# A change to a kernel

A Trainium2 kernel in raw Bass. Each change is traced through the code before it is run; then its result is given, and at the end why.

## The inputs

The reference program's inputs, by name, type and shape:

~~~text
x: float32 [4, 512, 128]
ctx_1024: float32 [4, 77, 128]
mask_1xSxS2_ff0: float32 [1, 512, 77]
L0_attn_wq: float32 [128, 128]
L0_attn_bq: float32 [128]
L0_attn_wk: float32 [128, 128]
L0_attn_bk: float32 [128]
L0_attn_wv: float32 [128, 128]
L0_attn_bv: float32 [128]
L0_attn_wo: float32 [128, 128]
L0_attn_bo: float32 [128]
L0_xattn_Wq: float32 [128, 128]
L0_xattn_bq: float32 [128]
L0_xattn_Wk: float32 [128, 128]
L0_xattn_bk: float32 [128]
L0_xattn_Wv: float32 [128, 128]
L0_xattn_bv: float32 [128]
L0_xattn_Wo: float32 [128, 128]
L0_xattn_bo: float32 [128]
L0_ffn_gate_w: float32 [128, 8]
L0_ffn_gate_b: float32 [8]
L0_ffn_w1: float32 [8, 128, 1024]
L0_ffn_b1: float32 [8, 1024]
L0_ffn_w2: float32 [8, 512, 128]
L0_ffn_b2: float32 [8, 128]
L1_attn_wq: float32 [128, 128]
L1_attn_bq: float32 [128]
L1_attn_wk: float32 [128, 128]
L1_attn_bk: float32 [128]
L1_attn_wv: float32 [128, 128]
L1_attn_bv: float32 [128]
L1_attn_wo: float32 [128, 128]
L1_attn_bo: float32 [128]
L1_xattn_kernel_q: float32 [128, 128]
L1_xattn_bias_q: float32 [128]
L1_xattn_kernel_k: float32 [128, 128]
L1_xattn_bias_k: float32 [128]
L1_xattn_kernel_v: float32 [128, 128]
L1_xattn_bias_v: float32 [128]
L1_ffn_w1: float32 [512, 128]
L1_ffn_conv_w: float32 [512, 1, 3]
L1_ffn_conv_b: float32 [512]
L1_ffn_w2: float32 [128, 512]
~~~

## The kernel

This version passes the check below. Parts that the changes do not touch are left out, as marked.

~~~python
from contextlib import ExitStack
import math
import numpy as np
import concourse.bass as bass
from concourse import mybir
from concourse.alu_op_type import AluOpType as ALU
ACT = mybir.ActivationFunctionType
AX = mybir.AxisListType
F32 = mybir.dt.float32
BF16 = mybir.dt.bfloat16
I32 = mybir.dt.int32
U32 = mybir.dt.uint32
P = 128
NB, S, D = 4, 512, 128
QT = S // P
NT = NB * QT
NH, HD = 16, 8
SC = 77
HG = 4
UNITS = NH // HG
UN = UNITS * NB
TERMS = 6
RUNS = 3
GR = 8
HR = HD * GR
SHIFT = 2
NE, FF = 8, 512
FC = FF // P
W_PIECES = NE + NE // 2
MT = 2 * NT + NE
CODED = 4
ROUND = 1.5 * 2 ** 23
VW = 32
EPS = 1e-5
FREE = 1
MASKED = -1e30
Q_RUNS = ((0, 3, 0, True), (3, 2, 1, True), (5, 1, 2, True))
K_RUNS = ((0, 3, 0, False), (3, 2, 0, False), (5, 1, 0, False))
def wait(e, sem, value):
    if isinstance(value, int) and value <= 0:
        return
    e.wait_ge(sem, value)
SLOT_DMAS = 2
TURNS = 3
class Attention:
    def __init__(self, name, ln, order, keys, causal):
        self.name, self.ln, self.order, self.keys, self.causal = name, ln, order, keys, causal
        self.kt = -(-keys // P)
        self.kp = min(keys, P)
        self.first = UN * order
        def item(q, n_q, h, n_h, n):
            return range(q, q + n_q), range(h, h + 2 * n_h - 1, 2), n
# ... lines 53 to 62 stand in the diff
        return kt * P if self.causal else 0
A0, X0, A1 = Attention("A0", 0, 0, S, True), Attention("X0", 1, 1, SC, False), Attention("A1", 3, 2, S, False)
ATTS = (A0, X0, A1)
STREAMS = (range(0, 2 * UN), range(2 * UN, 3 * UN))
def layer(g):
    return ATTS[g // UN]
def batch(g):
    return g % UN // UNITS
def last_of_stream(g):
    return (2 if g < 2 * UN else 3) * UN - 1
def chunk_at(g):
    return sum(layer(u).kt for u in range(g))
def maxima_beside(g, c):
    beside = [[], [], [], []]
    if g + 2 > last_of_stream(g):
        return beside
    items, kt = layer(g + 2).items, layer(g).kt
    left = list(range(len(items) * c // kt, len(items) * (c + 1) // kt))
    for i in range(4):
        if left and items[left[0]][1].start % 2 != i // 2:
            beside[i].append(left.pop(0))
    beside[3] += left
    return beside
def finished_in(g):
    u = g - (2 if layer(g) is X0 else 1)
    if g == X0.first:
        return None
    return u if u >= 0 and last_of_stream(u) == last_of_stream(g) else None
def beside_units():
    w = {(2, "a"): ("k", X0, 0), (3, "a"): ("v", X0, 0)}
    for b in range(NB - 1):
        w |= {(4 * b + 4, "c"): ("merge", A0, b), (4 * b + 5, "a"): ("proj", A0, b),
              (4 * b + 7, "b"): ("turn", X0, b), (4 * b + 7, "c"): ("q", X0, b)}
    w |= {(18, "a"): ("merge", A0, 3), (19, "a"): ("proj", A0, 3), (21, "a"): ("turn", X0, 3), (22, "a"): ("q", X0, 3)}
    for b, g in enumerate((23, 26, 30)):
        w |= {(g, "a"): ("merge", X0, b), (g + 1, "a"): ("proj", X0, b)}
    w |= {(32, "a"): ("q", A1, 2), (32, "c"): ("k", A1, 2), (33, "a"): ("v", A1, 2), (35, "b"): ("turn", A1, 3),
          (35, "c"): ("q", A1, 3), (36, "a"): ("k", A1, 3), (37, "c"): ("v", A1, 3)}
    for b in range(NB - 1):
        w |= {(36 + 4 * b, "c"): ("merge", A1, b), (37 + 4 * b, "a"): ("proj", A1, b)}
    return w
BESIDE = beside_units()
MOMENTS_IN = {5: (X0, 0), 9: (X0, 1), 13: (X0, 2), 19: (X0, 3), 33: (A1, 3)}
NORM_IN = {6: (X0, 0), 10: (X0, 1), 14: (X0, 2), 20: (X0, 3), 34: (A1, 3)}
SPLIT_IN = {3: (X0, 0, 1), 8: (X0, 0, 0), 12: (X0, 1, 0), 16: (X0, 2, 0), 23: (X0, 3, 0),
            33: (A1, 2, 0), 34: (A1, 2, 1), 36: (A1, 3, 0), 37: (A1, 3, 1)}
def split_number(a, b, z):
    if a is X0:
        return 2 * NB + (0 if z else 1 + b)
    return (0 if a is A0 else 3 * NB + 1) + 2 * b + z
def qf_read_by(a, b, z):
    if a is X0 or b == 0:
        return split_number(a, b, 0 if a is A1 else z)
    return split_number(a, b - 1, z) + 1
def stacked_by(a, b, z):
    if z == 0:
        return 16 * RUNS * (NB * a.order + b + 1)
    return 16 * RUNS * (b + 1 if a is A0 else NB + 1 if a is X0 else NB + 2 + b)
def build(nc, d, out):
    es = ExitStack()
    with es:
        def sb(name, shape, dt=F32):
            return es.enter_context(nc.sbuf_tensor(name, shape, dt))
        def ps(name, shape, dt=F32):
            return es.enter_context(nc.psum_tensor(name, shape, dt))
        def sem(name):
            return es.enter_context(nc.semaphore(name))
        s = {n: sem(f"att_{n}") for n in """up_in up_dve up_act part1 rest part2 part3 roped
            stacked_q stacked_k values neg_hi neg scores probs masked pv pv_out reciprocal biased""".split()}
        s["filled"] = [sem(f"filled{i}") for i in range(TURNS)]
        s["emptied"] = [sem(f"emptied{i}") for i in range(TURNS)]
        s["slot"] = [sem(f"slot{i}") for i in range(UNITS)]
        s["shifted"] = [sem(f"shifted{i}") for i in range(UNITS)]
        chunk0 = [chunk_at(g) for g in range(3 * UN + 1)]
        xs = sb("x_sb", [P, NT, D])
        stats = sb("stats", [P, QT, 6])
        mv = sb("mv", [P, QT, 2])
        var = sb("var", [P, QT])
        rstd = sb("rstd", [P, QT])
        mhalf = sb("mhalf", [P, QT])
        xn = sb("xn", [P, QT, D])
        xnT = sb("xnT", [P, 2, S])
# ... lines 145 to 152 stand in the diff
        vx = sb("vx", [P, NB, D])
        stk = sb("stk", [P, UNITS, 2, 2, S], BF16)
        fill = sb("fill", [P, 2, S], BF16)
        vsl = sb("vsl", [P, UNITS, QT, HG, VW])
        mx = sb("mx", [P, 2, 2, 2, QT])
        neg = sb("neg", [P, 2, 2, 2, 2, QT], BF16)
        negT = sb("negT", [8 * QT, 2, P], BF16)
        probs = sb("probs", [P, 2, HG, S])
        oT = sb("oT", [P, 2, S])
        rec = sb("rec", [P, QT, HG])
        otok = sb("otok", [P, 2, QT, D])
        okT = sb("okT", [P, S])
        wts = {}
        for a in ATTS:
            wts[a.name] = {k: sb(f"{a.name}_{k}", [P, D]) for k in ("wq", "wk", "wv", "wo")}
            wts[a.name] |= {k: sb(f"{a.name}_{k}", [P, 1]) for k in ("bq", "bk", "bv")}
            wts[a.name] |= {"bo": sb(f"{a.name}_bo", [P, D])}
        wsw = [sb(f"A0_w{k}_swapped", [P, D]) for k in "qk"]
        bsw = [sb(f"A0_b{k}_swapped", [P, 1]) for k in "qk"]
        cos_sin = sb("cos_sin", [P, 2, S])
        qf = cos_sin
        ctxT = sb("ctxT", [P, NB * SC])
        gate_w, gate_b = sb("gate_w", [P, NE]), sb("gate_b", [1, NE])
        w12 = sb("w12", [P, W_PIECES, 2 * FF])
        w1 = w12[:, 0:NE]
        w2 = w12[:, NE:W_PIECES].rearrange("p a n -> p (a n)").rearrange("p (e c n) -> p e c n", e=NE, c=FC)
        b1p, b2p = sb("b1p", [P, NE * 2 * FF], BF16), sb("b2p", [P, NE * D], BF16)
        BIAS = (NE * 2 * FF + NE * D + FF) // P
        bias_in, bias_part = sb("bias_in", [P, BIAS]), sb("bias_part", [P, 3, BIAS], BF16)
        onesb = sb("onesb", [P, P], BF16)
        before = sb("before", [P, P], BF16)
        iota_e = sb("iota_e", [P, NE])
        iota_t = sb("iota_t", [P, MT])
        xn_all = vraw
        lg = sb("lg", [P, QT, NE])
        top = sb("top", [P, QT, 8])
        top_at = sb("top_at", [P, QT, 8], U32)
        top_f = sb("top_f", [P, QT, 2])
        top_v = sb("top_v", [P, NT, 2])
        picked = sb("picked", [P, 2, NT, NE])
        routed = sb("routed", [P, NT, NE], BF16)
        small = {k: sb(f"moe_{k}", [P, NE]) for k in ("count", "tiles", "cum", "base")}
        routed_sum = sb("routed_sum", [P, NE], BF16)
        place = sb("place", [P, NT, NE])
        place_of = sb("place_of", [P, 2, NT, NE])
        place_f = sb("place_f", [P, 2, NT])
        place_u = sb("place_u", [P, 2, NT], U32)
        tile_le = sb("tile_le", [P, MT, NE])
        tile_f = sb("tile_f", [P, MT])
        tile_code, tile_e = sb("tile_code", [P, MT // CODED]), sb("tile_e", [P, MT // CODED], I32)
        gate = sb("gate", [P, 2, NT])
        gate_t = sb("gate_t", [P, 2, NT])
        zero = sb("zero", [P, D])
        dve_step = sb("dve_step", [1, 1])
        xw = {k: sb(f"X1_{k}", [P, D]) for k in ("wq", "wk", "wv")}
        xb_ = {k: sb(f"X1_{k}", [P, 1]) for k in ("bq", "bk")}
        x_bv = sb("X1_bv", [P, D])
        xmask = sb("xmask", [P, QT, SC])
        x_kT = sb("x_kT", [P, NB * SC])
        x_v = sb("x_v", [SC, NB, D])
        x_lg = sb("x_lg", [P, QT, SC])
        x_neg, x_sum, x_rec = sb("x_neg", [P, QT]), sb("x_sum", [P, QT]), sb("x_rec", [P, QT])
        f_w1, f_w2 = sb("f_w1", [P, FF]), sb("f_w2", [P, FC, D])
        f_w1c = sb("f_w1c", [P, 3, FF])
        f_w2q = sb("f_w2q", [P, FC, D], BF16)
        f_taps = sb("f_taps", [P, 3, FF])
        f_cb = sb("f_cb", [P, FF], BF16)
        f_abs, f_mean, f_inv = sb("f_abs", [P, 2]), sb("f_mean", [P, 2]), sb("f_inv", [P, 2])
        onesf = sb("onesf", [P, P])
        f_amax, f_scale, f_back = sb("f_amax", [P, QT]), sb("f_scale", [P, QT]), sb("f_back", [P, QT])
        f_xT = stk[:].rearrange("p u z h n -> p (u z h n)").bitcast(F32)[:, 0:NB * (S + 2)].rearrange("p (b n) -> p b n", b=NB)
# ... lines 224 to 227 left out
        bank_turn = [ps(f"bank_turn{i}", [P, S]) for i in range(TURNS)]
        bank_max, bank_misc = bank_turn[0:2], bank_turn[2]
        bank_st = [ps(f"bank_st{i}", [P, 2, S]) for i in range(2)]
        bank_pv = ps("bank_pv", [P, S])
        scr_xn = nc.dram_tensor("routed_tokens", [MT * P, D], F32).ap()
        scr_y = nc.dram_tensor("expert_outputs", [MT * P, D], F32).ap()
        scr = {a.name: nc.dram_tensor(f"stack_{a.name}", [2, NB, NH, HD, GR, S], BF16).ap() for a in ATTS}
# ... lines 235 to 239 left out
        s_const = sem("s_const")
# ... lines 241 to 256 left out
        def moments_dve(e, ln, b):
# ... lines 258 to 271 left out
            e.tensor_scalar(var[:], mv[:, :, 1], EPS, None, ALU.add).then_inc(s_var, 1)
# ... lines 273 to 293 left out
                normed(b + 1)
                moments_dve(e, ln, b + 2)
                second(b)
            first(NB - 2)
            normed(NB - 1)
            second(NB - 2)
            first(NB - 1)
            second(NB - 1)
        def norm_pool(e, ln, b):
            e.wait_ge(s_var, 4 * ln + b + 1)
            e.tensor_tensor(rstd[:], var[:], mhalf[:], ALU.pow).then_inc(s_rstd, 1)
        taken, away = [0], [0] * TURNS
        last_take = [-TURNS + i for i in range(TURNS)]
        OPEN = 10 ** 6
        def take_bank(e, key, i=None, out=0):
            if i is None:
                there = [k for k in range(TURNS) if away[k] <= taken[0]] or [k for k in range(TURNS) if away[k] < OPEN]
                i = min(there, key=lambda k: last_take[k])
            taken[0] += 1
            last_take[i], away[i] = taken[0], out if out == OPEN else taken[0] + out
            place_no[key] = (i, jobs[i])
            jobs[i] += 1
            wait(e, s["emptied"][i], place_no[key][1])
            return bank_turn[i]
        def close_bank(key, out):
            away[place_no[key][0]] = taken[0] + out
        def bank_of(key):
            return bank_turn[place_no[key][0]]
        def filled(key):
            i, n = place_no[key]
            return s["filled"][i], n + 1
        def emptied(key):
            i, n = place_no[key]
            return s["emptied"][i], n + 1
        def is_filled(key):
            return s["filled"][place_no[key][0]]
        def is_emptied(key):
            return s["emptied"][place_no[key][0]]
        def norm_pe(e, ln, b):
            n = 4 * ln + b
            e.wait_ge(s_xn, n + 1)
            bank = take_bank(e, ("normed", n), None if ln in (A0.ln, X0.ln, A1.ln) else 2, out=3)
            for j in range(QT):
                i = e.transpose(bank[:, j * P:(j + 1) * P], xn[:, j, :], ident[:])
            i.then_inc(is_filled(("normed", n)), 1)
            turned_at[n] = filled(("normed", n))
        def norm_act(e, ln, b):
            n = 4 * ln + b
            e.wait_ge(*filled(("normed", n)))
            if n > 1:
                e.wait_ge(*xnT_free[n - 2])
            e.copy(xnT[:, n % 2], bank_of(("normed", n))[:]).then_inc(is_emptied(("normed", n)), 1)
        def turned_x(e, ln, b):
            n = 4 * ln + b
            e.wait_ge(*emptied(("normed", n)))
            return xnT[:, n % 2]
        def between(e, norm, first, second):
            norm(0)
            for b in range(0, NB - 2):
                first(b)
                norm(b + 1)
                second(b)
            first(NB - 2)
            norm(NB - 1)
            second(NB - 2)
            first(NB - 1)
            second(NB - 1)
        def behind(e, norm, work):
            between(e, norm, work, lambda b: None)
        def heads(h):
# ... lines 364 to 371 stand in the diff
            if m == 0:
                e.wait_ge(s["slot"][slot], 16 * SLOT_DMAS * (g // UNITS + 1))
            bank = take_bank(e, (g, m))
            at = 0
            for qt in tiles:
                for h in hs:
                    j, pp = heads(h)
                    r = rows_of(j)
# ... lines 380 to 390 stand in the diff
            tiles, hs, keys = a.items[m]
            k = len(tiles) * len(hs)
            if m == 0:
# ... lines 394 to 399 stand in the diff
        def neg_pool(e, g):
            for m in range(len(layer(g).items) - TURNS, len(layer(g).items)):
                e.wait_ge(*emptied((g, m)))
            if g > 1:
                e.wait_ge(*filled(("turn", g - 2)))
            src = mx[:, g % 2].rearrange("p j h q -> p j (h q)")
            of = neg[:, g % 2].rearrange("p j c h q -> p j c (h q)")
            e.tensor_copy(of[:, :, 0], src).then_inc(s["neg_hi"], 1)
            e.wait_ge(s["neg_hi"], g + 1)
            e.tensor_tensor(of[:, :, 1], src, of[:, :, 0], ALU.subtract).then_inc(s["neg"], 1)
        def turn_pe(e, g):
            e.wait_ge(s["neg"], g + 1)
            bank = take_bank(e, ("turn", g))
            e.transpose(bank[:].bitcast(BF16)[0:8 * QT, 0:P], neg[:, g % 2].rearrange("p j c h q -> p (j c h q)"),
                        identb[:]).then_inc(is_filled(("turn", g)), 1)
        def turn_dve(e, g):
            e.wait_ge(*filled(("turn", g)))
            if g > 1:
                e.wait_ge(s["shifted"][(g - 2) % UNITS], 16 * ((g - 2) // UNITS + 1))
            e.tensor_copy(negT[:, g % 2, :], bank_of(("turn", g))[:].bitcast(BF16)[0:8 * QT, 0:P])\
                .then_inc(is_emptied(("turn", g)), 1)
        def shift_sp(e, g):
            e.wait_ge(*emptied(("turn", g)))
            e.dma_start(stk[TERMS:P:P // (2 * SHIFT), g % UNITS, 0].rearrange("r h n -> r (h n)"),
                        negT[:, g % 2, :]).then_inc(s["shifted"][g % UNITS], 16)
        def load_sp(e, g):
            a, slot, b = layer(g), g % UNITS, batch(g)
            if a is not A0:
                e.wait_ge(s_filled, 16 * (len(fills_of(X0)) + (len(fills_of(A1)) if a is A1 else 0)))
            e.wait_ge(s["stacked_q"], stacked_by(a, b, 0))
            e.wait_ge(s["stacked_k"], stacked_by(a, b, 1))
            if g >= UNITS:
                e.wait_ge(s["scores"], 2 * chunk0[g - UNITS + 1])
            hh = slice(slot * HG, (slot + 1) * HG)
            e.dma_start(stk[:, slot, 0], scr[a.name][0, b, hh].rearrange("(i j) d t n -> (j d t) i n", j=2))\
                .then_inc(s["slot"][slot], 16)
            if a is X0:
                e.dma_start(stk[:, slot, 1, :, 0:SC], scr_kx[hh, :, :, b, :].rearrange("(i j) d t n -> (j d t) i n", j=2))\
                    .then_inc(s["slot"][slot], 16)
            else:
                e.dma_start(stk[:, slot, 1], scr[a.name][1, b, hh].rearrange("(i j) d t n -> (j d t) i n", j=2))\
                    .then_inc(s["slot"][slot], 16)
        def values_pool(e, g):
            a, slot, b = layer(g), g % UNITS, batch(g)
            if g >= UNITS:
                e.wait_ge(s["pv"], chunk0[g - UNITS + 1])
            if a is X0:
                e.wait_ge(*emptied(("v", X0.ln, 0)))
                i = e.tensor_copy(vsl[0:SC, slot, 0, :, 0:HD],
                                  vx[0:SC, b, slot * HG * HD:(slot + 1) * HG * HD].rearrange("p (h d) -> p h d", h=HG))
            else:
                value_wait(e, a, b)
                i = e.tensor_copy(vsl[:, slot, :, :, 0:HD],
                                  vraw[:, QT * b:QT * (b + 1), slot * HG * HD:(slot + 1) * HG * HD]
                                  .rearrange("p t (h d) -> p t h d", h=HG))
            i.then_inc(s["values"], 1)
        def value_wait(e, a, b):
            if a is A0:
                e.wait_ge(s["up_act"], b + 1)
            elif b < 2:
                e.wait_ge(s["up_act"], NB + 3 * (b + 1))
            else:
                e.wait_ge(*emptied(("v", A1.ln, b)))
        def scores_pe(e, g, kt, i):
            a, slot, j, pp = layer(g), g % UNITS, i // 2, i % 2
            if kt == 0 and i == 0:
                e.wait_ge(s["shifted"][slot], 16 * (g // UNITS + 1))
            q0 = a.first_query(kt)
            if pp == 0:
                wait(e, s["probs"], 2 * (chunk0[g] + kt - 1) + j + 1)
            r = rows_of(j)
            mm = e.matmul(bank_st[j][0:a.kp, pp, 0:S - q0], stk[r, slot, 1, pp, kt * P:kt * P + a.kp],
                          stk[r, slot, 0, pp, q0:S], start=True, stop=True)
            if pp == 1:
                mm.then_inc(s["scores"], 1)
        def probs_of(g, kt):
            return (kt if layer(g).kt > 1 else g) % 2
        def exp_act(e, g, kt, j):
            a = layer(g)
            n = S - a.first_query(kt)
# ... lines 480 to 484 left out
        def mask_pool(e, g, kt, j):
# ... lines 486 to 488 left out
            e.affine_select(out=o, in_=o, compare_op=ALU.is_ge, fill=0.0, base=0, pattern=[[0, 2], [1, P]],
                            channel_multiplier=-1).then_inc(s["masked"], 1)
        def pv_pe(e, g, kt):
# ... lines 492 to 497 left out
            e.wait_ge(s["masked"] if a.causal else s["probs"], 2 * n + 2)
            for h in range(HG):
                mm = e.matmul(bank_pv[VW * h:VW * (h + 1), q0:S], vsl[0:a.kp, slot, kt, h, :],
                              probs[0:a.kp, probs_of(g, kt), h, 0:S - q0], start=(kt == 0), stop=(kt == a.kt - 1),
                              skip_group_check=True)
            mm.then_inc(s["pv"], 1)
# ... lines 504 to 516 left out
        def finish_dve(e, g):
# ... lines 518 to 521 left out
            src = bank_of(("finish", g))[:].rearrange("p (q h c) -> p q h c", q=QT, h=HG)
# ... lines 523 to 526 left out
            e.tensor_tensor(otok[:, of % 2, :, hg * HG * HD:(hg + 1) * HG * HD].rearrange("p q (h c) -> p q h c", h=HG),
                            src[:, :, :, 0:HD], rec[:].unsqueeze(3).to_broadcast([P, QT, HG, HD]),
                            ALU.mult).then_inc(is_emptied(("finish", g)), 1)
# ... lines 530 to 537 left out
        def merge_act(e, a, b):
# ... lines 539 to 542 left out
            e.activation(okT[:], bank_of(("merge", of))[:], ACT.Identity, bias=wts[a.name]["bv"][:])\
                .then_inc(is_emptied(("merge", of)), 1)
        def proj_pe(e, a, b, part):
# ... lines 546 to 550 left out
            bank = bank_of(("proj", of))
# ... lines 552 to 557 left out
        def proj_dve(e, a, b):
# ... lines 559 to 562 left out
            e.tensor_tensor(xb, xb, bank_of(("proj", of))[:].rearrange("p (q d) -> p q d", q=QT), ALU.add)\
                .then_inc(is_emptied(("proj", of)), 1)
        def bias_pool(e, a, b):
# ... lines 566 to 573 left out
            e.tensor_tensor(xb, xb, wts[a.name]["bo"][:].unsqueeze(1).to_broadcast([P, QT, D]), ALU.add)\
                .then_inc(s["biased"], 1)
        def stage_q_pe(e, a, b, z, part):
# ... lines 577 to 586 left out
            cols = slice(0, S // 2) if part == 0 else slice(S // 2, S)
            i = e.matmul(bank_of(key)[:, cols], wts[a.name]["wk" if z else "wq"][:], xnT[:, n % 2, cols], start=True, stop=True)
# ... lines 589 to 593 left out
        def stage_v_pe(e, a, b, part):
# ... lines 595 to 598 left out
            bank = bank_of(key)
# ... lines 600 to 611 left out
        def stage_q_act(e, a, b, z):
            n, key = NB * SC if a is X0 and z else S, ("qk"[z], a.ln, b)
            e.wait_ge(*filled(key))
            e.wait_ge(s["rest"], qf_read_by(a, b, z))
            e.activation(qf[:, z, 0:n], bank_of(key)[:, 0:n], ACT.Identity, bias=wts[a.name]["bk" if z else "bq"][:])\
                .then_inc(is_emptied(key), 1)
        def stage_v_act(e, a, b):
            key = ("v", a.ln, b)
            e.wait_ge(*filled(key))
            if a is X0:
                e.copy(vx[0:SC].rearrange("p b d -> p (b d)"), bank_of(key)[0:SC]).then_inc(is_emptied(key), 1)
            else:
                e.copy(vraw[:, QT * b:QT * (b + 1)].rearrange("p q d -> p (q d)"), bank_of(key)[:]).then_inc(is_emptied(key), 1)
        def split_pool(e, a, b, z, step):
            n, k = split_number(a, b, z), NB * SC if a is X0 and z else S
# ... lines 627 to 642 left out
        def stack_dma(e, a, b, z):
            e.wait_ge(s["part3"], split_number(a, b, z) + 1)
            n = NB * SC if a is X0 and z else S
# ... lines 646 to 784 left out
        def unit_pool(e, g):
            a = layer(g)
            for c in range(a.kt):
                if a.causal:
# ... lines 789 to 857 left out
        def stage0_dve(e, b):
            for z in range(2):
                e.wait_ge(s["up_in"], 5 * b + 2 * z + 1)
                wait(e, s["roped"], 2 * (b - 1) + z + 1)
                e.scalar_tensor_tensor(probs[:, 0, z], up_banks[2 * z], wts["A0"]["bk" if z else "bq"][:], cos_sin[:, 0],
                                       ALU.add, ALU.mult).then_inc(s["up_dve"], 1)
                e.wait_ge(s["up_in"], 5 * b + 2 * z + 2)
                e.scalar_tensor_tensor(probs[:, 0, 2 + z], up_banks[2 * z + 1], bsw[z][:], cos_sin[:, 1],
                                       ALU.add, ALU.mult).then_inc(s["up_dve"], 1)
# ... lines 867 to 872 left out
        def roped_pool(e, b):
            for z in range(2):
                e.wait_ge(s["up_dve"], 4 * b + 2 * z + 2)
                wait(e, s["rest"], 2 * (b - 1) + z + 1)
                e.tensor_tensor(roped(z), probs[:, 0, z], probs[:, 0, 2 + z], ALU.add).then_inc(s["roped"], 1)
# ... lines 878 to 927 left out
        def all_maxima_pe(e, g):
            for k in range(len(layer(g).items)):
                max_pe(e, g, k)
        def all_maxima_dve(e, g):
            for k in range(len(layer(g).items)):
# ... lines 933 to 1087 left out
        m = {n: sem(f"M0_{n}") for n in """gate_proj logits top top_at top_f picked routed kept sum_in
            rank count floor cum base place tile_le tile_f tile_e
# ... lines 1090 to 1093 left out
        def moe_dve(e, ln):
            def work(b):
# ... lines 1096 to 1110 left out
                for k in range(2):
                    e.tensor_tensor(picked[:, k, bass.ds(4 * b, QT), :],
                                    iota_e[:].unsqueeze(1).to_broadcast([P, QT, NE]),
                                    top_f[:, :, k].unsqueeze(2).to_broadcast([P, QT, NE]),
                                    ALU.is_equal).then_inc(m["picked"], 1)
                e.wait_ge(m["picked"], 2 * (b + 1))
                e.tensor_tensor(routed[:, bass.ds(4 * b, QT), :], picked[:, 0, bass.ds(4 * b, QT), :],
                                picked[:, 1, bass.ds(4 * b, QT), :], ALU.add).then_inc(m["routed"], 1)
            paced_dve(e, ln, lambda b: None, work, kept=True)
            e.wait_ge(m["routed"], NB)
            with nc.allow_low_precision("sums of up to 16 ones"):
                e.tensor_reduce(routed_sum[:], routed[:].rearrange("p t n -> p n t"), AX.X, ALU.add)\
# ... lines 1123 to 1125 left out
            e.tensor_scalar(small["count"][:], bank_max[1][:, 0:NE], P - 1.0, 1.0 / P, ALU.add, ALU.mult)\
                .then_inc(m["floor"], 1)
            e.wait_ge(m["floor"], 1)
            e.tensor_scalar(small["tiles"][:], small["count"][:], -0.5 + 0.5 / P, ROUND, ALU.add, ALU.add)\
                .then_inc(m["floor"], 1)
            e.wait_ge(m["floor"], 2)
            e.tensor_scalar(small["count"][:], small["tiles"][:], -ROUND, None, ALU.add).then_inc(m["floor"], 1)
            e.wait_ge(m["floor"], 3)
            e.tensor_tensor_scan(small["cum"][:], onesf[:, 0:NE], small["count"][:], 0.0, ALU.mult, ALU.add)\
                .then_inc(m["cum"], 1)
            e.wait_ge(m["cum"], 1)
            e.tensor_tensor(small["base"][:], small["cum"][:], small["count"][:], ALU.subtract).then_inc(m["base"], 1)
# ... lines 1138 to 1140 left out
            e.wait_ge(m["base"], 1)
            e.scalar_tensor_tensor(place[:], small["base"][:].unsqueeze(1).to_broadcast([P, NT, NE]),
                                   float(P), bank_max[0][:, 0:NT * NE].rearrange("p (t n) -> p t n", n=NE),
                                   ALU.mult, ALU.add).then_inc(m["place"], 1)
# ... lines 1145 to 1148 left out
            e.tensor_reduce(place_f[:], place_of[:], AX.X, ALU.add).then_inc(m["place"], 1)
# ... lines 1150 to 1152 left out
            e.tensor_reduce(tile_f[:], tile_le[:], AX.X, ALU.add).then_inc(m["tile_f"], 1)
# ... lines 1154 to 1156 left out
            for n in range(1, CODED + 1):
                g = MT // CODED - (n == CODED)
                e.scalar_tensor_tensor(tile_code[:, 0:g], tile_f[:, n:MT:CODED], float(NE ** n),
                                       (tile_f[:, 0:MT:CODED] if n == 1 else tile_code[:])[:, 0:g], ALU.mult, ALU.add)\
# ... lines 1161 to 1164 left out
            e.tensor_scalar(gate[:, 1], gate_t[:, 1], 1.0, None, ALU.add).then_inc(m["plus"], 1)
# ... lines 1166 to 1188 left out
        def combine_dve(e, ln, b):
            e.wait_ge(m["got"][b], 16 * 2 * QT)
            for k in range(2):
                for j in range(QT):
# ... lines 1193 to 1195 left out
                    e.scalar_tensor_tensor(xj, got[:, bass.ds(4 * b + j, 1), k].rearrange("p o d -> p (o d)"),
                                           gate[:, k, bass.ds(4 * b + j, 1)], xj, ALU.mult, ALU.add).then_inc(m["weighed"], 1)
# ... lines 1198 to 1228 left out
        def moe_pe(e, ln):
# ... lines 1230 to 1260 left out
            def hidden(t, k, ex, z):
# ... lines 1262 to 1266 left out
                mm = e.matmul(o, onesb[:], b1p[:, bass.ds(ex * (2 * FF) + z * FF, FF)], start=False, stop=True)
                if z == 1:
                    mm.then_inc(m["hidden"], 1)
            def turn_act(t):
                e.wait_ge(m["act"], t + 1)
                for c in range(FC):
                    mm = e.transpose(t_bank[:, c * P:(c + 1) * P], act[:, c * P:(c + 1) * P], ident[:])
                mm.then_inc(m["actT"], 1)
# ... lines 1275 to 1339 left out
        c = {n: sem(f"X1_{n}") for n in "k_proj k_out v_proj v_out q_proj q_out logits masked neg probs probsT probsT_out out recip".split()}
# ... lines 1341 to 1343 left out
        def cross_pe(e, ln):
# ... lines 1345 to 1351 left out
            def weights(b):
# ... lines 1353 to 1357 left out
                e.wait_ge(c["masked"], FREE + b)
# ... lines 1359 to 1392 left out
        def cross_dve(e, ln):
            e.wait_ge(c["v_proj"], 1)
            e.tensor_tensor(x_v[:], bank_pv[0:SC].rearrange("p (b d) -> p b d", b=NB),
                            x_bv[0:SC].unsqueeze(1).to_broadcast([SC, NB, D]), ALU.add).then_inc(c["v_out"], 1)
            def scores(b):
                e.wait_ge(c["logits"], FREE + b + 1)
                e.wait_ge(c["probs"], FREE + QT * b)
                e.scalar_tensor_tensor(x_lg[:], bank_max[1][:, 0:QT * SC].rearrange("p (q k) -> p q k", q=QT),
                                       1 / math.sqrt(D), xmask[:], ALU.mult, ALU.add).then_inc(c["masked"], 1)
                e.wait_ge(c["masked"], FREE + b + 1)
                e.tensor_reduce(x_neg[:], x_lg[:], AX.X, ALU.max, negate=True).then_inc(c["neg"], 1)
            def output(b):
# ... lines 1405 to 1408 left out
                for j in range(QT):
                    xj = x_tile(4 * b + j).rearrange("p o d -> p (o d)")
                    i = e.scalar_tensor_tensor(xj, bank_st[1][:, 0, j * P:(j + 1) * P], x_rec[:, j:j + 1], xj,
                                               ALU.mult, ALU.add)
# ... lines 1413 to 1420 left out
        def weights_dve(e):
            w = (f_w1[:], f_w2[:].rearrange("p c d -> p (c d)"))
            for k in range(2):
                e.tensor_reduce(f_abs[:, k:k + 1], w[k], AX.X, ALU.add, apply_absolute_value=True).then_inc(f["abs"], 1)
# ... lines 1425 to 1429 left out
            for k in range(2):
                e.tensor_scalar(w[k], w[k], f_inv[:, k:k + 1], ROUND, ALU.mult, ALU.add).then_inc(f["q1"], 1)
            e.wait_ge(f["q1"], 2)
            for k in range(2):
                e.tensor_scalar(w[k], w[k], -ROUND, 1.0, ALU.add, ALU.min).then_inc(f["q2"], 1)
# ... lines 1435 to 1440 left out
        def ffn_dve(e, ln):
            def integers(b):
# ... lines 1443 to 1452 left out
                for j in range(QT):
                    i = e.tensor_scalar(xn[:, j], xn[:, j], f_scale[:, j:j + 1], ROUND, ALU.mult, ALU.add)
                i.then_inc(f["n1"], 1)
                e.wait_ge(f["n1"], b + 1)
                e.tensor_scalar(xn[:], xn[:], -ROUND, 127.0, ALU.add, ALU.min).then_inc(f["n2"], 1)
# ... lines 1458 to 1468 left out
            for end in (0, S + 1):
                i = e.memset(f_xT[:, :, end:end + 1], 0.0)
            i.then_inc(f["ends"], 1)
            def quantize(t, j):
# ... lines 1473 to 1486 left out
                e.tensor_scalar(f_hm[:, k], f_h[:, k], f_hscale[:, k:k + 1], ROUND, ALU.mult, ALU.add)\
# ... lines 1488 to 1491 left out
            def add(t, b, j):
# ... lines 1493 to 1495 left out
                e.scalar_tensor_tensor(xj, bank_st[1][:, k, 0:D], f_hback[:, k:k + 1], xj, ALU.mult, ALU.add)\
                    .then_inc(x_done["F1"], 1)
            quantize(0, 0)
            def step(t, b, j):
                if in_range(t, 1):
                    quantize(t + 1, j + 1)
                add(t, b, j)
# ... lines 1503 to 1544 left out
        def ffn_act(e, ln):
            for b in range(0, NB):
                e.wait_ge(f["xT"], b + 1)
                e.copy(f_xT[:, bass.ds(b, 1), 1:S + 1].rearrange("p o n -> p (o n)"), bank_misc[:]).then_inc(f["xT_out"], 1)
# ... lines 1549 to 1561 left out
                if in_range(t, 3):
                    current(b, j + 3)
                e.wait_ge(f["hm2"], t + 1)
                e.activation(f_hq[:, k], f_hm[:, k], ACT.Copy, bias=-ROUND).then_inc(f["hq"], 1)
                e.wait_ge(f["hT"], t + 1)
                e.activation(f_hT[:, k], f_tb[:, 0:FF], ACT.Copy).then_inc(f["hT_out"], 1)
            current(0, 0)
            current(0, 1)
            silu(0, 0)
            current(0, 2)
            tile_steps(e, step)
        def norms_pool(e, ln):
            for b in range(0, NB):
                norm_pool(e, ln, b)
        part_srcs = [(d["M0_b1"], b1p, NE * 2 * FF), (d["M0_b2"], b2p, NE * D), (d["F1_cb"], f_cb, FF)]
        at = [0]
        for _, _, n in part_srcs:
            at.append(at[-1] + n // P)
        def parts_pool(e):
            e.wait_ge(s_pin, 16 * len(part_srcs))
            e.tensor_copy(bias_part[:, 0, 0:at[-1]], bias_in[:, 0:at[-1]]).then_inc(s_p, 1)
            e.wait_ge(s_p, 1)
            e.tensor_tensor(bias_in[:, 0:at[-1]], bias_in[:, 0:at[-1]], bias_part[:, 0, 0:at[-1]], ALU.subtract).then_inc(s_p, 1)
            e.wait_ge(s_p, 2)
            e.tensor_copy(bias_part[:, 1, 0:at[-1]], bias_in[:, 0:at[-1]]).then_inc(s_p, 1)
            e.wait_ge(s_p, 3)
            e.tensor_tensor(bias_in[:, 0:at[-1]], bias_in[:, 0:at[-1]], bias_part[:, 1, 0:at[-1]], ALU.subtract).then_inc(s_p, 1)
            e.wait_ge(s_p, 4)
            e.tensor_copy(bias_part[:, 2, 0:at[-1]], bias_in[:, 0:at[-1]]).then_inc(s_p, 1)
        def parts_in_dma(e):
            for (src, _, n), o in zip(part_srcs, at):
                e.dma_start(bias_in[:, o:o + n // P], src.rearrange("o (p c) -> (o p) c", p=P)).then_inc(s_pin, 16)
        def parts_out_sp(e):
            e.wait_ge(s_p, 5)
            e.wait_ge(s_padb, 1)
            for (_, dst, n), o in zip(part_srcs, at):
                for i in range(3):
                    e.dma_start(dst[i:i + 1, :], bias_part[:, i, o:o + n // P]).then_inc(s_b1p, 16)
        def on_all(row):
            return row.to_broadcast([P, D])
        def column(row):
            return row.rearrange("o p -> p o")
        def loads_of(a, names):
            return [(wts[a.name][k][:], d[f"{a.name}_{k}"]) for k in names]
        def out_loads_of(a):
            return loads_of(a, ["wo"]) + [(wts[a.name]["bv"][:], column(d[f"{a.name}_bv"])),
                                          (wts[a.name]["bo"][:], on_all(d[f"{a.name}_bo"]))]
        loads = loads_of(A0, ("wq", "bq")) + [(wsw[0][:], d["A0_wq_swapped"]), (bsw[0][:], d["A0_bq_swapped"])]
        loads += [(cos_sin[:], d["cos_sin"])]
        loads += loads_of(A0, ("wk", "bk")) + [(wsw[1][:], d["A0_wk_swapped"]), (bsw[1][:], d["A0_bk_swapped"])]
        loads += loads_of(A0, ("wv",))
        out_loads = out_loads_of(A0)
        soon = loads_of(X0, ("wq", "wk", "wv", "bq", "bk")) + out_loads_of(X0) + [(ctxT[:], d["ctxT"])]
        later = loads_of(A1, ("wq", "wk", "wv", "bq", "bk")) + out_loads_of(A1)
        later += [(gate_w[:], d["M0_gate_w"]), (gate_b[:], d["M0_gate_b"])]
        later += [(xw[k][:], d[f"X1_{k}"]) for k in xw] + [(xb_[k][:], d[f"X1_{k}"]) for k in xb_]
        later += [(x_bv[:], on_all(d["X1_bv"])), (xmask[:], d["xmask"].rearrange("(q p) k -> p q k", p=P))]
        later += [(f_w1[:], d["F1_w1"]), (f_w2[:], d["F1_w2"].rearrange("(c p) n -> p c n", p=P))]
        later += [(f_taps[:, k], d["F1_taps"][k:k + 1, :].to_broadcast([P, FF])) for k in range(3)]
        def fills_of(a):
            l = [(scr[a.name][z, :, :, :, t].rearrange("b h d n -> (h d) b n"),
                  fill[:, z].unsqueeze(1).to_broadcast([P, NB, S])) for t in range(TERMS, GR) for z in range(1 if a is X0 else 2)]
            if a is X0:
                l.append((scr_kx[:, :, TERMS:GR].rearrange("h d t b n -> (h d) t (b n)"),
                          fill[:, 1, 0:NB * SC].unsqueeze(1).to_broadcast([P, GR - TERMS, NB * SC])))
            return l
        def fill_dma(e, a):
            for dst, src in fills_of(a):
                e.dma_start(dst, src).then_inc(s_filled0 if a is A0 else s_filled, 16)
        def weights_sp(e, n):
# ... lines 1632 to 1638 stand in the diff
            cross_pe(e, 4)
            ffn_pe(e, 5)
        @block.sync
        def _(e):
            tokens = d["x"].rearrange("(t p) d -> p t d", p=P)
            e.dma_start(xs[:, 0:QT], tokens[:, 0:QT]).then_inc(s_x0, 16)
            for dst, src in loads:
                e.dma_start(dst, src).then_inc(s_w, 16)
            e.dma_start(xs[:, QT:NT], tokens[:, QT:NT]).then_inc(s_x, 16)
            e.wait_ge(s_fill, 1)
            fill_dma(e, A0)
            for dst, src in out_loads:
                e.dma_start(dst, src).then_inc(s_out_w, 16)
            for dst, src in soon:
                e.dma_start(dst, src).then_inc(s_soon, 16)
            first_stream_sp(e)
            moe_sp(e)
            second_stream_sp(e)
            e.wait_ge(x_done["F1"], NT)
            e.dma_start(out.rearrange("(t p) d -> p t d", p=P), xs[:]).then_inc(s_out, 16)
            e.wait_ge(s_out, 16)
        @block.gpsimd
        def _(e):
            starts_at_one = [m["logits"], m["y_out"]] + m["stored"]
            starts_at_one += [c[n] for n in "q_out masked probsT_out logits probsT recip out probs".split()]
            starts_at_one += [f["xT_out"], f["silu"]]
            for free in starts_at_one:
                e.sem_inc(free, FREE)
            e.memset(mhalf[:], -0.5)
            e.memset(ones_row[:], 1.0)
            e.memset(onesb[:], 1.0)
            e.memset(onesf[:], 1.0)
            for z in range(2):
                i = e.memset(fill[:, z], float(z))
            i.then_inc(s_fill, 1)
            e.memset(zero[:], 0.0).then_inc(m["zeroed"], 1)
            e.iota(iota_e[:], pattern=[[1, NE]], base=0, channel_multiplier=0, allow_small_or_imprecise_dtypes=True)
            e.iota(iota_t[:], pattern=[[1, MT]], base=0, channel_multiplier=0, allow_small_or_imprecise_dtypes=True)
            e.memset(ident[:], 1.0).then_inc(s_const, 1)
            e.wait_ge(s_const, 1)
            e.affine_select(out=ident[:], in_=ident[:], compare_op=ALU.is_equal, fill=0.0, base=0,
# ... lines 1680 to 1699 stand in the diff
            second_stream_pool(e)
            norms_pool(e, 4)
            norms_pool(e, 5)
        @block.vector
        def _(e):
# ... lines 1705 to 1711 stand in the diff
            cross_dve(e, 4)
            ffn_dve(e, 5)
        @block.scalar
        def _(e):
            first_stream_act(e)
            moe_act(e, 2)
            second_stream_act(e)
            cross_act(e, 4)
            ffn_act(e, 5)
def lay_out(i):
    t = lambda v: np.ascontiguousarray(np.asarray(v).T)
    col = lambda v: np.asarray(v).reshape(P, 1)
    row = lambda v: np.asarray(v).reshape(1, -1)
    o = {"x": np.asarray(i["x"]).reshape(NT * P, D), "ctxT": t(np.asarray(i["ctx_1024"]).reshape(NB * SC, D)),
         "xmask": np.asarray(i["mask_1xSxS2_ff0"])[0]}
    for name, src in (("A0", "L0_attn_"), ("A1", "L1_attn_")):
        o |= {f"{name}_w{k}": t(i[f"{src}w{k}"]) for k in "qkvo"}
        o |= {f"{name}_b{k}": (col if k in "qk" else row)(i[f"{src}b{k}"]) for k in "qkvo"}
    o |= {f"X0_w{k}": np.asarray(i[f"L0_xattn_W{k}"]) for k in "qkvo"}
    o |= {f"X0_b{k}": (col if k in "qk" else row)(i[f"L0_xattn_b{k}"]) for k in "qkvo"}
    pair = np.arange(D) ^ 1
    for k in "qk":
        o[f"A0_w{k}_swapped"] = np.ascontiguousarray(o[f"A0_w{k}"][:, pair])
        o[f"A0_b{k}_swapped"] = np.ascontiguousarray(o[f"A0_b{k}"][pair])
    f32 = np.float32
    rate = np.exp((f32(2.0) * np.arange(HD // 2, dtype=f32) / f32(HD) * f32(math.log(10000.0))).astype(f32))
    theta = (np.arange(S, dtype=f32)[None, :] / rate[:, None]).astype(f32).astype(np.float64)
    which = (np.arange(D) % HD) // 2
    sign = np.where(np.arange(D) % 2 == 0, -1.0, 1.0)[:, None]
    o["cos_sin"] = np.stack([np.cos(theta)[which], sign * np.sin(theta)[which]], axis=1).astype(f32)
    o |= {"M0_gate_w": i["L0_ffn_gate_w"], "M0_gate_b": row(i["L0_ffn_gate_b"]), "M0_b1": row(i["L0_ffn_b1"]), "M0_b2": row(i["L0_ffn_b2"])}
    w2 = np.asarray(i["L0_ffn_w2"]).reshape(NE // 2, 2, FC, P, D).transpose(0, 3, 1, 2, 4).reshape(NE // 2, P, 2 * FF)
    o["M0_w"] = np.concatenate([np.asarray(i["L0_ffn_w1"]), w2])
    o |= {f"X1_w{k}": i[f"L1_xattn_kernel_{k}"] for k in "qkv"}
    o |= {f"X1_b{k}": (col if k in "qk" else row)(i[f"L1_xattn_bias_{k}"]) for k in "qkv"}
    o |= {"F1_w1": t(i["L1_ffn_w1"]), "F1_taps": np.ascontiguousarray(np.asarray(i["L1_ffn_conv_w"])[:, 0, :].T),
          "F1_cb": row(i["L1_ffn_conv_b"]), "F1_w2": t(i["L1_ffn_w2"])}
    return {k: np.ascontiguousarray(v) for k, v in o.items()}
def kernel(**inputs):
    import concourse.bacc as bacc
    from concourse.bass_utils import run_bass_kernel_spmd
    nc = bacc.Bacc("TRN2", target_bir_lowering=False, num_devices=1)
    arrays = {f"in_{k}": v for k, v in lay_out(inputs).items()}
    d = {k[3:]: nc.dram_tensor(k, v.shape, mybir.dt.from_np(v.dtype), kind="ExternalInput").ap() for k, v in arrays.items()}
    out = nc.dram_tensor("out", (NT * P, D), F32, kind="ExternalOutput").ap()
    build(nc, d, out)
    r = run_bass_kernel_spmd(nc, [arrays], core_ids=[0])
    return r.results[0]["out"].reshape(NB, S, D)
~~~

## The check

Each version is built for the chip and then run in the instruction-level simulator with its race detector on. The run must end, and the outputs must be finite and agree with the reference within bounds. A version can fail by a data race, a semaphore race, a deadlock, NaN or inf, wrong values, a read of memory that it has not written, or a refusal by the build. The simulator fills memory that was never written with NaN and refuses most reads of bytes that still belong to an earlier tile.

## Change 1, to the kernel above

~~~diff
--- before.py
+++ after.py
@@ -53,10 +53,7 @@
         if keys < P:
             self.items = [item(q, 2, j, 2, keys) for j in (1, 0) for q in range(0, QT, 2)]
         elif causal:
-            self.items = [item(0, 1, 1, 2, P), item(1, 1, 1, 2, 2 * P), item(0, 1, 0, 2, P),
-                          item(2, 1, 1, 1, 3 * P), item(2, 1, 0, 1, 3 * P), item(1, 1, 0, 2, 2 * P),
-                          item(2, 1, 3, 1, 3 * P), item(3, 1, 1, 1, 4 * P), item(2, 1, 2, 1, 3 * P),
-                          item(3, 1, 3, 1, 4 * P), item(3, 1, 0, 1, 4 * P), item(3, 1, 2, 1, 4 * P)]
+            self.items = [item(q, 1, h, 1, (q + 1) * P) for q in range(QT) for h in (1, 3, 0, 2)]
         else:
             self.items = [item(q, 1, h, 1, keys) for q in range(QT) for h in (1, 3, 0, 2)]
     def first_query(self, kt):
@@ -145,8 +142,7 @@
         ident = sb("ident", [P, P])
         identb = sb("identb", [P, P], BF16)
         ones_row = sb("ones_row", [1, P])
-        pair_q, even_q = sb("pair_q", [P, 2 * P], BF16), sb("even_q", [P, 2 * P], BF16)
-        behind_pair, behind_even = sb("behind_pair", [P, 2 * P], BF16), sb("behind_even", [P, 2 * P], BF16)
+        ahead_of = sb("ahead_of", [P, S], BF16)
         parts = sb("parts", [P, 2, 3, S], BF16)
         rest = sb("rest", [P, 2, S])
         vraw = sb("vraw", [P, NT, D])
@@ -364,8 +360,6 @@
             return h % 2, h // 2
         def rows_of(j):
             return slice(HR * j, HR * (j + 1))
-        def half(t, j):
-            return t[rows_of(j), P * j:P * (j + 1)]
         def max_pe(e, g, m):
             a, slot = layer(g), g % UNITS
             tiles, hs, keys = a.items[m]
@@ -380,11 +374,7 @@
                     o = bank[:, at:at + keys]
                     at += keys
                     mm = e.matmul(o, stk[r, slot, 0, pp, qt * P:(qt + 1) * P], stk[r, slot, 1, pp, 0:keys],
-                                  start=True, stop=not a.causal)
-                    if a.causal:
-                        o = o[:, qt * P:(qt + 1) * P]
-                        e.matmul(o, half(pair_q, j), half(behind_pair, j), start=False, stop=False)
-                        mm = e.matmul(o, half(even_q, j), half(behind_even, j), start=False, stop=True)
+                                  start=True, stop=True)
             mm.then_inc(is_filled((g, m)), 1)
         def max_dve(e, g, m):
             a = layer(g)
@@ -394,6 +384,10 @@
                 wait(e, s["neg"], g - 1)
             e.wait_ge(*filled((g, m)))
             o = mx[:, g % 2, hs.start % 2, hs.start // 2:hs.start // 2 + len(hs), tiles.start:tiles.stop]
+            if a.causal:
+                e.tensor_tensor_reduce(bank_of((g, m))[:, 0:keys], bank_of((g, m))[:, 0:keys], ahead_of[:, S - keys:S], -1.0, 3e38,
+                                       ALU.add, ALU.min, o.rearrange("p h q -> p (h q)")).then_inc(is_emptied((g, m)), 1)
+                return
             e.tensor_reduce(o.rearrange("p h q -> p q h"),
                             bank_of((g, m))[:, 0:k * keys].rearrange("p (q h k) -> p q h k", q=len(tiles), h=len(hs)),
                             AX.X, ALU.max, negate=True).then_inc(is_emptied((g, m)), 1)
@@ -1632,7 +1626,7 @@
             e.dma_start(w12[:, n:n + 1], d["M0_w"][n:n + 1].rearrange("a p n -> p a n")).then_inc(s_experts, 16)
         @block.tensor
         def _(e):
-            e.wait_ge(s_const, 5)
+            e.wait_ge(s_const, 4)
             first_stream_pe(e)
             moe_pe(e, 2)
             second_stream_pe(e)
@@ -1680,20 +1674,10 @@
                             pattern=[[-1, P]], channel_multiplier=1)
             e.affine_select(out=before[:], in_=onesb[:], compare_op=ALU.is_gt, fill=0.0, base=0,
                             pattern=[[1, P]], channel_multiplier=-1)
-            for t in (pair_q, even_q):
-                e.memset(t[:], 1.0)
-            for t in (behind_pair, behind_even):
-                i = e.memset(t[:], MASKED)
-            i.then_inc(s_const, 1)
+            e.memset(ahead_of[:], 0.0).then_inc(s_const, 1)
             e.wait_ge(s_const, 2)
-            for t, op, base in ((pair_q, ALU.is_ge, 0), (even_q, ALU.is_equal, 0), (behind_pair, ALU.is_ge, -2),
-                                (behind_even, ALU.is_equal, -1)):
-                i = e.affine_select(out=t[:], in_=t[:], compare_op=op, fill=0.0, base=base,
-                                    pattern=[[1, 2 * P]], channel_multiplier=-2)
-            i.then_inc(s_const, 1)
-            e.wait_ge(s_const, 3)
-            e.affine_select(out=pair_q[:], in_=pair_q[:], compare_op=ALU.is_ge, fill=0.0, base=1,
-                            pattern=[[-1, 2 * P]], channel_multiplier=2).then_inc(s_const, 1)
+            e.affine_select(out=ahead_of[:], in_=ahead_of[:], compare_op=ALU.is_ge, fill=MASKED, base=S - P,
+                            pattern=[[-1, S]], channel_multiplier=1).then_inc(s_const, 1)
             e.tensor_copy(identb[:], ident[:]).then_inc(s_const, 1)
             first_stream_pool(e)
             moe_pool(e, 2)
@@ -1705,7 +1689,7 @@
             e.memset(b1p[:], 0.0)
             e.memset(b2p[:], 0.0)
             e.memset(f_cb[:], 0.0).then_inc(s_padb, 1)
-            e.wait_ge(s_const, 5)
+            e.wait_ge(s_const, 4)
             first_stream_dve(e)
             moe_dve(e, 2)
             second_stream_dve(e)
~~~

### Trace

1. The diff, hunk by hunk.
- `Attention.__init__`: the causal item list goes from 12 mixed items to 16 of one query tile and one head, with `(q + 1) * P` keys.
- SBUF: four bf16 `[P, 2 * P]` masks leave and `ahead_of` bf16 `[P, S]` arrives.
- `half` is removed.
- `max_pe`: the two masking matmuls go, and each score matmul becomes `start=True, stop=True`.
- `max_dve`: a causal branch issues `tensor_tensor_reduce` on a turn bank, in place, with `ahead_of` as second input and one column of `mx` as accumulator.
- PE and Vector waits on `s_const` fall from 5 to 4.
- Pool: the mask construction becomes one memset and one `affine_select`.

2. Item list. For A0, q=0 gives heads 1, 3, 0, 2 with 128 keys, and q=3 the same heads with 512 keys. One item fills at most 512 fp32 columns, exactly one 2 KiB bank. `item` yields `range(q, q+1)` and `range(h, h+1)`, so k=1. All 4 × 4 pairs (q, h) occur once, so every column of `mx[:, g % 2]` is written before `neg_pool` reads it.

3. Does 16 instead of 12 upset `maxima_beside`? With kt=4, chunk c receives items 4c to 4c+3. Their head parities are 1, 1, 0, 0. Slots i=0 and 1 accept odd heads and i=2 and 3 accept even ones, so each slot takes one and nothing is left over. At g=13 the target is g+2=15, the last causal unit; at g=14 it is X0, whose four items are unchanged. Nothing is dropped.

4. Can bank accounting go out of step? `take_bank(e, (g, m))` records the bank and its job number, and `max_dve` uses `bank_of((g, m))` with `is_emptied((g, m))`, one increment per item. The early `return` follows an instruction carrying that increment, so it does not skip an empty. The PE's `mm.then_inc(is_filled((g, m)), 1)` is still once per item. `neg_pool` waits on items 13, 14 and 15 of A0 by length rather than a literal 12. Earlier items precede these on the Vector queue, which the Trainium skill calls strict FIFO. The larger item count does alter which of the three banks later jobs choose; each choice waits `emptied` for its own job number. The unit scheduling lines are left out, so the full interleaving cannot be replayed here; no printed wait depends on 12.

5. Is the mask right? `ahead_of` keeps 0 where `S - P + p - c >= 0`, and otherwise holds -1e30. The slice starts at c = S - keys, so key k sits at c = k + S - keys. The kept condition becomes k <= keys - P + p. With keys = (q+1)·128 that is k <= 128q + p, the causal rule. At q=0, the slice is columns 384 to 511 and p=0 keeps only c=384, k=0. At q=3 the slice is columns 0 to 511 and p=127 keeps all of k up to 511. Every row keeps at least one key.

6. Is the reduction the same number? The operands are add, factor -1.0, min, initial 3e38. Taken as (score + mask) × -1.0 reduced with min, an allowed key gives -score and a masked one gives about +1e30. The minimum is -max over the allowed keys, as `negate=True` with max gives. Adding 0 in fp32 is exact; 3e38 is below the fp32 maximum and -1e30 is in bf16's range. The Trainium skill does not give this builder's argument order; the constants fit only the reading in which the factor applies to the sum.

7. Are the operands legal? The inputs are one PSUM tensor and one SBUF tensor, within the PSUM page's limit of one PSUM tensor input for VectorE. The output is fp32 in PSUM, a 4-byte write. The accumulator `o` is `mx[:, g % 2, h % 2, h // 2 : +1, q : q+1]`, shape [P,1,1]. Does `"p h q -> p (h q)"` fail because h steps QT? Both sizes are 1. The printed `f_xT[:, bass.ds(b, 1), 1:S + 1].rearrange("p o n -> p (o n)")` merges a unit dimension whose step S+2 does not match either, so such a merge builds.

8. Does the in-place PSUM write race? The matmul finishes before `wait_ge(*filled((g, m)))`; the single Vector instruction reads and writes the same elements at the same addresses. The next PE user waits for `emptied`, raised on completion, and starts with `start=True`, overwriting whatever the Vector engine left. Removing the follow-up accumulating matmuls leaves no group open. Closed by `wait(e, s["emptied"][i], ...)`.

9. Is `mx` overwritten early? At m=0 the retained `wait(e, s["neg"], g - 1)` holds unit g until unit g-2's negatives are finished. This sits ahead of the new branch, so it covers it.

10. `s_const`. The ident memset gives 1; the `ahead_of` memset gives 2; Pool waits 2 before selecting in place; the select gives 3; the `identb` copy gives 4. PE and Vector wait for all 4, so Vector sees a finished `ahead_of` and PE a finished `identb`. Is ident complete for that copy? Its select precedes the `ahead_of` memset that raised 2, and the copy touches each core's own partitions, which the Trainium skill's GPSIMD page says a core serves in its own order. The wait for 2 can be met only by both memsets, since later increments come behind it.

11. Space and leftovers. Masks shrink from 2048 to 1024 bytes per partition. The printed uses of `half`, `pair_q`, `even_q` and the behind masks are all in removed lines.

12. Weighing. Values, counts, operands and waits agree in the printed lines. The riskiest access is the in-place bank write by `tensor_tensor_reduce`, closed by `filled` before and `emptied` after. Residual doubt is the instruction's argument convention and bank choices in unprinted scheduling lines. The forecast is a pass.

Verdict before the run: it passes the check (chance of passing: 73 in 100).

### Result

The version passed the check. It also gave the right result on a Trainium2 chip.

## Why change 1 passed

A near version failed with a data race:

~~~text
RaceCondition: Single-core race (core 0)
WRITE(masked) without proper synchronization with prior op WRITE(masked) which is DVE instruction #84, but this WRITE is only synchronized with DVE instructions through #83.
Prior Instruction I-9535 : DVE TENSOR_TENSOR_REDUCE_ADD_MIN wait:S[filled1]>=3 out=[dt.bfloat16@masked_set:[[512, 128], [1, 128]], dt.float32@mx_set+12:[[32, 128], [1, 1]]] in=[dt.float32@bank_turn1_set:[[512, 128], [1, 128]], dt.bfloat16@ahead_of_set+384:[[512, 128], [1, 128]], 300000000000000000000000000000000000000, -1] isa_opcode=174 verify=True op_name=TENSOR_TENSOR_REDUCE_ADD_MIN rd1_en=True subdim=0 shape=CustomDveShape.TTSS imm2=0.0 row=1 perf_max=0 stateful=False 
[cut]
~~~

From that version to this one:

~~~diff
--- before.py
+++ after.py
@@ -144,5 +144,4 @@
         ones_row = sb("ones_row", [1, P])
         ahead_of = sb("ahead_of", [P, S], BF16)
-        masked = sb("masked", [P, S], BF16)
         parts = sb("parts", [P, 2, 3, S], BF16)
         rest = sb("rest", [P, 2, S])
@@ -387,5 +386,5 @@
             o = mx[:, g % 2, hs.start % 2, hs.start // 2:hs.start // 2 + len(hs), tiles.start:tiles.stop]
             if a.causal:
-                e.tensor_tensor_reduce(masked[:, 0:keys], bank_of((g, m))[:, 0:keys], ahead_of[:, S - keys:S], -1.0, 3e38,
+                e.tensor_tensor_reduce(bank_of((g, m))[:, 0:keys], bank_of((g, m))[:, 0:keys], ahead_of[:, S - keys:S], -1.0, 3e38,
                                        ALU.add, ALU.min, o.rearrange("p h q -> p (h q)")).then_inc(is_emptied((g, m)), 1)
                 return
~~~

The likeliest break is the full-width output that `tensor_tensor_reduce` must write, besides its one `mx` column. The version writes it back into `bank_of((g, m))[:, 0:keys]`. That bank is already under a handshake. `max_dve` starts after `e.wait_ge(*filled((g, m)))`, the instruction ends with `.then_inc(is_emptied((g, m)), 1)`, and `take_bank` makes the next PE user wait on `emptied` for its job number. A later Vector write to the same bank therefore sits behind PE work that waited for this one.

The near version sent the output to one `masked` buffer shared by every item. The message names I-9535, DVE #84, writing `masked` and `mx`, and reports a later write of `masked` synchronized only through #83. The later instruction is not named; likely it is the next causal maximum, in another bank. Its `filled` wait covers that bank's history, and it does not cover #84.

The deciding rule comes from the message: two writes of the same bytes on one Vector queue need more than queue order, a wait or an explicit drain between them. The VectorE page points the same way, since it denies that DRAIN makes a same-engine read-after-write safe. The mask is right as well: `base=S - P` with the slice `S - keys:S` keeps k <= 128q + p.

The trace in hindsight. Step 8 decided it: the in-place write is enclosed by `filled` and `emptied`.

Step 8 also says the next PE user "starts with `start=True`"; the printed `norm_pe` and `turn_pe` use `e.transpose` with no such argument, and the `emptied` wait is what protects them.

Step 4 closes `neg_pool` with "strict FIFO"; the near message shows only that queue order on DVE does not by itself order two Vector writes, which is another case. The waited `emptied` increments of items 13, 14 and 15 are what cover the earlier items, which precede them on the Vector queue.

The pass settles step 6's argument order, and step 7's merge, which the near message also shows built as `[1, 1]`. Steps 3, 5, 9, 10 and 11 recount correctly.

To carry over. When a fused Vector reduction replaces a plain one, check who orders successive writes of its full-width output. A bank inside a filled/emptied handshake has that order; one shared scratch buffer written by items in different banks needs a wait or an explicit drain of its own.
